# Start-up schedule of the graph-attention kernel reworked: projection and weighting of the last node group moved into chunk 0's product loop, across all five engines

A Trainium2 kernel in raw Bass, reviewed for correctness before it was run.

## The reference

~~~python
import numpy as np
import jax
import jax.numpy as jnp
def _softmax(x, axis=-1):
    return jax.nn.softmax(x, axis=axis)
def _gelu(x):
    return jax.nn.gelu(x, approximate=True)
def _silu(x):
    return jax.nn.silu(x)
def _sigmoid(x):
    return jax.nn.sigmoid(x)
def _layernorm(x, axis=-1, eps=1e-05):
    m = jnp.mean(x, axis=axis, keepdims=True)
    v = jnp.var(x, axis=axis, keepdims=True)
    return (x - m) / jnp.sqrt(v + eps)
def _scatter_add(tgt, idx, src, axis=0):
    return tgt.at[idx].add(src)
def _segment_sum(src, seg, n):
    return jax.ops.segment_sum(src, seg, n)
kernel_name = 'mk_adj_preln_d1_adj_r2_eeea70'
def setup_inputs(seed: int=0):
    np.random.seed(seed)
    _w = jnp.asarray
    def _rec_inputs():
        import jax
        import jax.numpy as jnp
        _gk = jax.random.key(seed)
        x = -0.0005207 + 1.001 * jax.random.normal(jax.random.fold_in(_gk, 1), (4096, 128), jnp.float32)
        _a = jax.random.bernoulli(jax.random.fold_in(_gk, 2), 0.00195312, (4096, 4096))
        adj = _a.astype(jnp.int32)
        return (x, adj)
    x, adj = _rec_inputs()
    def _L0_gnn_setup():
        import jax, jax.numpy as jnp
        import numpy as np
        ALPHA = 0.2
        MASK_VAL = -9000000000000000.0
        key = jax.random.key(seed)
        k1, k2, k3, k4 = jax.random.split(key, 4)
        N, Fin, Fout = (4096, 128, 128)
        h = jax.random.normal(k1, (N, Fin), dtype=jnp.float32)
        adj = jax.random.randint(k2, (N, N), 0, 2, dtype=jnp.int32)
        W = jax.random.normal(k3, (Fin, Fout), dtype=jnp.float32) * 0.06
        a = jax.random.normal(k4, (2 * Fout, 1), dtype=jnp.float32) * 0.06
        return {'h': h, 'adj': adj, 'W': W, 'a': a}
    _L0_gnn_all = _L0_gnn_setup()
    _L0_gnn_in = {k: v for k, v in _L0_gnn_all.items() if k in ('W', 'a')}
    del _L0_gnn_all
    return {'x': x, 'adj': adj, 'L0_gnn_W': _L0_gnn_in['W'], 'L0_gnn_a': _L0_gnn_in['a']}
def reference(x, adj, L0_gnn_W, L0_gnn_a):
    import jax
    import jax.numpy as jnp
    def _L0_gnn_ref(h, adj, W, a):
        import jax, jax.numpy as jnp
        import numpy as np
        ALPHA = 0.2
        MASK_VAL = -9000000000000000.0
        Fout = W.shape[1]
        Wh = h @ W
        a1, a2 = (a[:Fout, 0], a[Fout:, 0])
        e = (Wh @ a1)[:, None] + (Wh @ a2)[None, :]
        e = jnp.where(e > 0, e, ALPHA * e)
        e = jnp.where(adj > 0, e, MASK_VAL)
        attention = jax.nn.softmax(e, axis=1)
        h_prime = attention @ Wh
        return jax.nn.elu(h_prime)
    h = jnp.maximum(_layernorm(x, axis=-1), 0.0)
    x = x + _L0_gnn_ref(h, adj, L0_gnn_W, L0_gnn_a)
    return x
_drawn_inputs = setup_inputs
def setup_inputs(seed=0):
    import zlib
    import numpy as np
    out = dict(_drawn_inputs(seed))
    spreads = {}
    factors = {}
    for name, (base, spread) in spreads.items():
        noise = np.random.default_rng([zlib.crc32(name.encode()), seed]).standard_normal(out[name].shape)
        drawn = base * np.exp(spread * noise) if base else spread * noise
        out[name] = jnp.asarray(drawn.astype(out[name].dtype))
    for name, factor in factors.items():
        out[name] = (out[name] * factor).astype(out[name].dtype)
    return out
~~~

## The kernel before

This version passed the check below.

Parts that the change does not touch are left out, as marked.

~~~python
from contextlib import ExitStack
import math
import concourse.bass as bass
from concourse import mybir
ALU = mybir.AluOpType
ACT = mybir.ActivationFunctionType
AX = mybir.AxisListType
F32 = mybir.dt.float32
F16 = mybir.dt.float16
BF16 = mybir.dt.bfloat16
I32 = mybir.dt.int32
U32 = mybir.dt.uint32
U8 = mybir.dt.uint8
P = 128
BT = 4
BLOCK = BT * P
CT = 2 * BT
CHUNK = CT * P
EPS = 1e-5
ALPHA = 0.2
B = 1.0 - ALPHA
LOG_WEIGHT = 7.5 * math.log(2.0)
LOG_VALUE = 10.0 * math.log(2.0)
SEED = 2.0 ** -50
WEIGHT_RANGE = (0.6, 60000.0)
VALUE_SQUARES = 60000.0 ** 2
VALUE_RMS = 4.0
MASKED = 9e15
RING = 4
QUARTER = 32
WORDS = 4
PT = 3
def bass_graph_attention(nc: bass.Bass, x: bass.AP, adj: bass.AP, w: bass.AP, a: bass.AP, out: bass.AP):
    N, F = x.shape
    T = N // P
    NB = N // BLOCK
    G = NB // 2
    C = N // CHUNK
    U = NB
    SETS = C - 2
    ORDER = [[*range(U)] if c <= SETS else [4, 5, 0, 6, 1, 7, 2, 3] for c in range(C)]
    LOADS = [(0, u, None) for u in range(2)] + [(0, (u, u + 1), k) for u in (2, 4, 6) for k in range(2)]
    LOADS += [(1, (u, u + 1), k) for u in (0, 2, 4, 6) for k in range(2)] + [(SETS, (u, u + 1), k) for u in (0, 2) for k in range(2)]
    LOADS += [(c, None, h) for c in (SETS, SETS + 1) for h in range(4)]
    LOADS += [(SETS + 1, (u, u + 1), k) for u in (0, 2) for k in range(2)]
    SHARED = U + RING
    FILLED = [len([b for b in range(a % RING, a + 1, RING) if (LOADS[b][1] is None) == (LOADS[a][1] is None)]) for a in range(C * U)]
    V = F + 1
    W2 = F + 2
    VP = 160
    LO, HI = 0, 1
    BANKS = ((0, 3), (3, 6), (6, 8))
    assert F == P and w.shape == (F, F) and N == 4096
    x_v = x.rearrange("(b p q) f -> b p q f", p=P, q=BT)
    out_v = out.rearrange("(c b p q) f -> c p b q f", b=2, p=P, q=BT)
# ... lines 56 to 63 left out
    with ExitStack() as ctx:
        def sb(name, shape, dt):
            return ctx.enter_context(nc.sbuf_tensor(name, shape, dt))
        def ps(name, shape, dt):
            return ctx.enter_context(nc.psum_tensor(name, shape, dt))
        def sem(name):
            return ctx.enter_context(nc.semaphore(name))
# ... lines 71 to 146 left out
        PAIRS = {SETS: (0, 1), SETS + 1: (3, 2)}
# ... lines 148 to 150 left out
        def acc_bank(k):
            t0, t1 = BANKS[k]
            return acc[:, k, 0:(t1 - t0) * V].rearrange("p (t v) -> p t v", v=V)
        def projected(bank, n):
            return bank[:, 0:n * W2].rearrange("p (t f) -> p t f", f=W2)
        def group(g):
            return slice(g * CT, (g + 1) * CT)
        def turned_bank(b):
            return mask_t[:, 1, b % 2, :]
        def rows_of(c):
# ... lines 161 to 258 left out
        GEN_STEPS = 10
        OUT_DMAS = C - 1 + 3
        SP_QUARTERS, ACT_QUARTERS = (0, 1), (2, 3)
        MOVES = 4 * 4
# ... lines 263 to 269 left out
        def _(sp):
            def load_x(b):
                sp.dma_start(x_sb[:, b * BT:(b + 1) * BT, :], x_v[b]).then_inc(x_in[b], 16)
            def load_raw(at, k):
                c, u, h = LOADS[at]
                if h is None:
# ... lines 276 to 278 left out
            def load_set(at):
                c, _, h = LOADS[at]
                for k in SP_QUARTERS:
                    sp.dma_start(raw[k * QUARTER:(k + 1) * QUARTER, at % RING], adj_set[c, 1, h, k]).then_inc(set_in[at % RING], 16)
            def load_rows(c):
                sp.dma_start(rows_of(c).rearrange("p t f -> p (t f)"), x_lin[c]).then_inc(rows_in[c], 16)
            for b in range(4):
                load_x(b)
            load_raw(0, 0)
            for b in range(4, 6):
                load_x(b)
            load_raw(0, 1)
            for b in range(6, NB):
                load_x(b)
            for at in range(1, C * U):
                if LOADS[at][1] is None:
                    sp.wait_ge(act_bytes, 2 * (at - RING) + 1)
                    load_set(at)
                else:
                    for k in range(2 if at < SHARED else 1):
                        if (at, k) == (RING, 0):
                            sp.wait_ge(first_bytes, 1)
                        elif at >= RING:
                            sp.wait_ge(act_bytes, 2 * (at - RING) + (k if LOADS[at][2] is None else 1))
                        load_raw(at, k)
            sp.wait_ge(words_free, SETS * U * BT)
            sp.wait_ge(val_moved, MOVES)
# ... lines 306 to 330 left out
        def _(pool):
            nc.gpsimd.memset(ident[:], 0.0).then_inc(ident_ready, 1)
            pool.wait_ge(ident_ready, 1)
            nc.gpsimd.affine_select(out=ident[:], in_=ident[:], compare_op=ALU.not_equal, fill=1.0, base=0,
                                    pattern=[[-1, P]], channel_multiplier=1).then_inc(ident_ready, 1)
            pool.wait_ge(ident_ready, 2)
            nc.gpsimd.tensor_copy(ident_b[:], ident[:]).then_inc(ident_ready, 1)
            nc.gpsimd.memset(ones[:], 1.0)
            nc.gpsimd.memset(seed_row[:], SEED).then_inc(consts, 1)
            nc.gpsimd.memset(val_word[:, :, :, V // 2:VP // 2], 0.0).then_inc(pad_clear, 1)
            pool.sem_inc(hp_ready, 1)
            def inverse_deviation(i, t0, t1):
                pool.wait_ge(var_ready, i + 1)
                nc.gpsimd.tensor_tensor(half_rstd[:, t0:t1], var4[:, t0:t1], minus_half[:, 0:t1 - t0], ALU.pow).then_inc(rstd_ready, 1)
            def centre(b):
                pool.wait_ge(mean_in, b // 2 + 2)
                pool.wait_ge(ht_ps, b - 1)
                for q in range(2, BT):
                    t = b * BT + q
                    last = nc.gpsimd.tensor_scalar(hn[:, b % 2, q], x_sb[:, t], -2.0, twice[:, t:t + 1], ALU.mult, ALU.add)
                last.then_inc(hn_pool, 1)
            def weigh(g):
                pool.wait_ge(z_ready, 2)
                if g == 2:
                    pool.wait_ge(vl_first, 2)
                if g == 3:
                    pool.wait_ge(vl_ready, 1)
                nc.gpsimd.tensor_tensor(v32[:, g % 2], wh_sb[:, group(g), 0:F],
                                        dv[:, group(g)].unsqueeze(2).broadcast_to([P, CT, F]), ALU.mult).then_inc(v32_ready, 1)
                pool.wait_ge(vh_ready, g + 2)
                nc.gpsimd.tensor_tensor(val[:, group(g), 1, 0:F], v32[:, g % 2], val[:, group(g), 0, 0:F], ALU.subtract
                                        ).then_inc(vl_ready, 1)
            inverse_deviation(0, 0, BT)
            inverse_deviation(1, BT, CT)
            for g in range(1, G):
                centre(2 * g)
                centre(2 * g + 1)
                inverse_deviation(g + 1, g * CT, (g + 1) * CT)
            for g in range(1, G):
                weigh(g)
            pool.wait_ge(vl_ready, G - 1)
            total = v32[:, 0]
            nc.gpsimd.tensor_tensor(total, wh_sb[:, group(0), 0:F], wh_sb[:, group(1), 0:F], ALU.add).then_inc(wh_sum, 1)
            for g in range(2, G):
                pool.wait_ge(wh_sum, g - 1)
                nc.gpsimd.tensor_tensor(total, total, wh_sb[:, group(g), 0:F], ALU.add).then_inc(wh_sum, 1)
            for i, n in enumerate((4, 2, 1)):
                pool.wait_ge(wh_sum, G - 1 + i)
                nc.gpsimd.tensor_tensor(total[:, 0:n], total[:, 0:n], total[:, n:2 * n], ALU.add).then_inc(wh_sum, 1)
            def tail(c):
                pool.wait_ge(rz_ready, c + 1)
                nc.gpsimd.tensor_tensor(hp[:], num[:, :, 0:F], rz[:].unsqueeze(2).broadcast_to([P, CT, F]), ALU.mult
                                        ).then_inc(hp_ready, 1)
                pool.wait_ge(neg_ready, c + 1)
                nc.gpsimd.tensor_scalar(hp[:], hp[:], 0.0, -1.0, ALU.max, ALU.add).then_inc(pos_ready, 1)
                pool.wait_ge(pos_ready, c + 1)
                if c >= SETS:
                    pool.wait_ge(rows_in[c], 16)
                nc.gpsimd.tensor_tensor(hp[:], hp[:], rows_of(c), ALU.add).then_inc(sum_ready, 1)
                pool.wait_ge(sum_ready, c + 1)
                pool.wait_ge(ex_ready, c + 1)
                nc.gpsimd.tensor_tensor(rows_of(c), hp[:], neg[:], ALU.add).then_inc(res_ready, 1)
                pool.wait_ge(res_ready, c + 1)
            def move_values():
                pool.wait_ge(vl_ready, G - 1)
                pool.wait_ge(pad_ready, 2)
                pool.wait_ge(ht_ps, NB)
                moves = 0
                for k in range(4):
                    for m in range(4):
                        if moves:
                            pool.wait_ge(val_moved, moves)
                        moves += 1
                        nc.gpsimd.tensor_copy(val_set_u[k * QUARTER:(k + 1) * QUARTER, 4 * m:4 * m + 4],
                                              val_u[m * QUARTER:(m + 1) * QUARTER, (4 + k) * BT:(5 + k) * BT]).then_inc(val_moved, 1)
                pool.wait_ge(val_moved, MOVES)
            tail(0)
            move_values()
            for c in range(1, C - 1):
                tail(c)
            pool.wait_ge(rows_in[C - 1], 16)
            nc.gpsimd.tensor_scalar(hp[:], rows_of(C - 1), -1.0, None, ALU.add).then_inc(less_one, 1)
            pool.drain().then_inc(pool_done, 1)
        @block.scalar
        def _(act):
            act.dma_start(w_sb[:, 0:F], w).then_inc(w_in, 16)
            act.dma_start(a_sb[:], a.rearrange("(k o) e -> k (o e)", k=2)).then_inc(w_in, 16)
            act.wait_ge(consts, 6)
            nc.scalar.activation(warm[:], warm[:], ACT.Exp).then_inc(warm_ready, 1)
            def centre(b):
# ... lines 421 to 423 left out
                for q in range(2) if b >= 2 else range(2, BT):
                    t = b * BT + q
                    last = nc.scalar.activation(hn[:, b % 2, q], x_sb[:, t], ACT.Identity, scale=-2.0, bias=twice[:, t:t + 1])
                last.then_inc(hn_act, 1)
            def rectify(b):
                act.wait_ge(ht_ps, b + 1)
                if b >= 4:
                    act.wait_ge(wh_ps, 3 * (b // 2 - 2) + 3)
                nc.scalar.activation(h_t[:, b % 4], turned_bank(b), ACT.Relu, scale=-1.0).then_inc(ht_ready, 1)
            def exponentials(g0, g1):
                act.wait_ge(wh_ready, 3 * g1)
                tt = slice(g0 * CT, g1 * CT)
                f1, f2 = (wh_sb[:, tt, F + u] for u in range(2))
                for row, f, scale, bias in ((gq[:, 0, tt], f1, -B, log_weight), (gq[:, 1, tt], f2, B, log_weight),
                                            (dv[:, tt], f2, ALPHA, log_value)):
                    nc.scalar.activation(row, f, ACT.Exp, scale=scale, bias=bias[:, 0:1]).then_inc(exps_ready, 1)
            def high_values(g, t0, t1):
                if g == 0:
                    act.wait_ge(v32_first, t1 // BT)
                else:
                    act.wait_ge(v32_ready, g)
                nc.scalar.copy(val[:, g * CT + t0:g * CT + t1, 0, 0:F], v32[:, g % 2, t0:t1]).then_inc(vh_ready, 1)
            def to_bytes(c, u, k):
                at = LOADS.index((c, u, None))
                act.wait_ge(raw_in[at % RING][k], FILLED[at] * 16)
                nc.scalar.activation(mask[:, mask_slot(c, u), k * BT:(k + 1) * BT], raw[:, at % RING, k * BT:(k + 1) * BT], ACT.Sign,
                                     scale=1.0, bias=step_bias[:, 0:1]).then_inc(act_bytes, 1)
            def one_of_two_to_bytes(at, i):
                c, units, h = LOADS[at]
                u = units[i]
# ... lines 454 to 457 left out
                nc.scalar.activation(mask[:, mask_slot(c, u), h * BT:(h + 1) * BT], raw_two[at % RING][:, :, i * BLOCK:(i + 1) * BLOCK], ACT.Sign,
                                     scale=1.0, bias=step_bias[:, 0:1]).then_inc(act_bytes, 1)
            def two_to_bytes(at):
                one_of_two_to_bytes(at, 0)
                one_of_two_to_bytes(at, 1)
            def set_to_bytes(c, h):
                at = LOADS.index((c, None, h))
                act.wait_ge(set_in[at % RING], 64 * FILLED[at])
                for k in range(2):
                    if c == SETS:
                        act.wait_ge(mean_ps, 1)
                        act.wait_ge(wh_ps, 3 * G)
                    elif k == 0:
# ... lines 471 to 473 left out
                    nc.scalar.activation(pair_bytes[PAIRS[c][k]][:, :, h],
                                         raw[:, at % RING, :, k * 256:(k + 1) * 256].rearrange("p t (m x) -> p m t x", m=2), ACT.Sign,
                                         scale=1.0, bias=step_bias[:, 0:1]).then_inc(act_bytes, 1)
            def load_half(at):
                if SHARED <= at < C * U:
                    c, u, h = LOADS[at]
# ... lines 480 to 483 left out
                    else:
                        act.dma_start(raw_two[at % RING][:, 2:BT], rows_of_two(c, u, h)[:, 2:BT]).then_inc(raw_in[at % RING][1], 16)
            def row_copy(g, k):
                act.wait_ge(spread_ps, 2 * g + k + 1)
                if g < SETS:
                    nc.scalar.copy(g_row[:, g * CHUNK + k * 512:g * CHUNK + (k + 1) * 512], mask_t[:, 0, k, :] if g == 0 else aux
                                   ).then_inc(grow_ready, 1)
                else:
                    nc.scalar.copy(g_row[:, g * CHUNK:(g + 1) * CHUNK].rearrange("p (l q k h) -> p k l q h", l=2, q=BT, k=2)[:, k],
                                   aux.rearrange("p (q h l) -> p l q h", q=BT, l=2)).then_inc(grow_ready, 1)
            def square(g):
                if g == 0:
                    act.wait_ge(vh_ready, 2 + G - 1)
                    act.wait_ge(val_moved, MOVES)
                else:
# ... lines 499 to 504 left out
            act.wait_ge(wt_ps, 1)
            nc.scalar.copy(wa_t[:], aux[:, 0:W2]).then_inc(wt_ready, 1)
            rectify(0)
            act.wait_ge(wa_ps, 1)
            nc.scalar.copy(w_sb[:, F:W2], aux[:, F:W2]).then_inc(wa_ready, 1)
            rectify(1)
            centre(2)
# ... lines 512 to 514 left out
            rectify(3)
            row_copy(0, 0)
            row_copy(0, 1)
            high_values(0, 0, BT)
            to_bytes(0, 0, 1)
            centre(4)
            centre(5)
            rectify(4)
            rectify(5)
            high_values(0, BT, CT)
            centre(6)
            centre(7)
            to_bytes(0, 1, 0)
            rectify(6)
            rectify(7)
            to_bytes(0, 1, 1)
            exponentials(1, G)
            two_to_bytes(2)
            two_to_bytes(3)
            high_values(1, 0, CT)
            two_to_bytes(4)
            high_values(2, 0, CT)
            two_to_bytes(5)
            high_values(3, 0, CT)
            row_copy(1, 0)
            two_to_bytes(6)
            row_copy(1, 1)
            one_of_two_to_bytes(7, 0)
            row_copy(2, 0)
            one_of_two_to_bytes(7, 1)
            row_copy(2, 1)
            one_of_two_to_bytes(8, 0)
            row_copy(3, 0)
            one_of_two_to_bytes(8, 1)
            load_half(8 + RING)
            one_of_two_to_bytes(9, 0)
            row_copy(3, 1)
            one_of_two_to_bytes(9, 1)
            load_half(9 + RING)
            def tail(c):
                act.wait_ge(hp_ready, c + 2)
                nc.scalar.activation(neg[:], hp[:], ACT.Relu, scale=-1.0).then_inc(neg_ready, 1)
                act.wait_ge(neg_ready, c + 1)
                nc.scalar.activation(neg[:], neg[:], ACT.Exp, scale=-1.0).then_inc(ex_ready, 1)
            def store(c):
                act.wait_ge(res_ready, c + 1)
                if c < SETS:
                    act.dma_start(out_v[c].rearrange("p b q f -> p b (q f)"),
                                  rows_of(c).rearrange("p (b q) f -> p b (q f)", b=2)).then_inc(out_done, 16)
                else:
                    act.dma_start(out_lin[c], rows_of(c).rearrange("p t f -> p (t f)")).then_inc(out_done, 16)
            for at in range(U + 2, C * U):
                c, u, h = LOADS[at]
                if u is None:
                    set_to_bytes(c, h)
                else:
                    two_to_bytes(at)
                load_half(at + RING)
                if at == 13:
                    tail(0)
# ... lines 575 to 594 left out
            with act.If(act.value_load(general[0:1, 0:1], min_val=0, max_val=1) > 0):
                act.sem_inc(gen_row, 1)
                with act.Fori(0, T) as t:
                    act.wait_ge(gen_spread, t + 1)
                    nc.scalar.copy(f2_row[:, bass.ds(t * P, P)], acc[:, 1, 0:P]).then_inc(gen_row, 1)
                with act.Fori(0, T) as t:
                    act.wait_ge(gen_max, t + 1)
# ... lines 602 to 606 left out
        def _(dve):
            links = [0]
            def link(ins):
                links[0] += 1
                ins.then_inc(dve_chain, 1)
                dve.wait_ge(dve_chain, links[0])
            nc.vector.memset(log_weight[:], LOG_WEIGHT).then_inc(consts, 1)
            nc.vector.memset(log_value[:], LOG_VALUE).then_inc(consts, 1)
            nc.vector.memset(step_bias[:], -0.5).then_inc(consts, 1)
            nc.vector.memset(warm[:], 0.0).then_inc(consts, 1)
            nc.vector.memset(minus_half[:], -0.5).then_inc(consts, 1)
            def row_halves(b):
                dve.wait_ge(x_in[b], 16)
                for t in range(b * BT, (b + 1) * BT):
                    last = nc.vector.bn_stats(stats[:, t, :], x_sb[:, t, :])
                return last
            def moments(i, t0, t1):
                tt = slice(t0, t1)
                nc.vector.tensor_tensor(twice[:, tt], stats[:, tt, 1], stats[:, tt, 4], ALU.add).then_inc(mean_in, 1)
                link(nc.vector.tensor_tensor(apart[:, tt], stats[:, tt, 1], stats[:, tt, 4], ALU.subtract))
                nc.vector.scalar_tensor_tensor(spread_sq[:, tt], stats[:, tt, 2], F * EPS, stats[:, tt, 5], ALU.add, ALU.add)
# ... lines 628 to 630 left out
            def centre(b):
                dve.wait_ge(mean_in, b + 1)
                for q in range(2):
                    t = b * BT + q
                    last = nc.vector.tensor_scalar(hn[:, b % 2, q], x_sb[:, t], -2.0, twice[:, t:t + 1], ALU.mult, ALU.add)
                last.then_inc(hn_dve, 1)
            def keep_projected(g, k):
                t0, t1 = BANKS[k]
                tt = slice(g * CT + t0, g * CT + t1)
                dve.wait_ge(wh_ps, 3 * g + k + 1)
                dve.wait_ge(rstd_ready, g + 2 if g else 1 + (t1 > BT))
                nc.vector.tensor_tensor(wh_sb[:, tt], projected(acc[:, k, :], t1 - t0),
                                        half_rstd[:, tt].unsqueeze(2).broadcast_to([P, t1 - t0, W2]), ALU.mult).then_inc(wh_ready, 1)
            def make_words(g0, g1, exps):
                tt = slice(g0 * CT, g1 * CT)
                dve.wait_ge(exps_ready, exps - 1)
                link(nc.vector.tensor_scalar(gq_hi[:, :, tt].bitcast(U32), gq[:, :, tt].bitcast(U32), 0xFFFFE000, None,
                                             ALU.bitwise_and))
                nc.vector.tensor_copy(gq_word_h[:, :, tt, HI], gq_hi[:, :, tt]).then_inc(word_ready, 1)
                nc.vector.tensor_tensor(gq_word_h[:, :, tt, LO], gq[:, :, tt], gq_hi[:, :, tt], ALU.subtract).then_inc(word_ready, 1)
            def split_weights_sums(g0, g1, exps):
                tt = slice(g0 * CT, g1 * CT)
                dve.wait_ge(exps_ready, exps)
                dve.wait_ge(pad_clear, 1)
                link(nc.vector.tensor_copy(val[:, tt, 0, F], dv[:, tt]))
                nc.vector.tensor_tensor(val[:, tt, 1, F], dv[:, tt], val[:, tt, 0, F], ALU.subtract).then_inc(z_ready, 1)
                dve.wait_ge(word_ready, 4 if g0 else 2)
                nc.vector.tensor_copy(val_word[:, tt, 0, V // 2 + 1], gq_word[:, 1, tt]).then_inc(pad_ready, 1)
            def first_values(k):
                tt = slice(k * BT, (k + 1) * BT)
                dve.wait_ge(exps_ready, 3)
                nc.vector.tensor_tensor(v32[:, 0, tt], wh_sb[:, tt, 0:F], dv[:, tt].unsqueeze(2).broadcast_to([P, BT, F]), ALU.mult
                                        ).then_inc(v32_first, 1)
            def first_low_values(k):
                tt = slice(k * BT, (k + 1) * BT)
                dve.wait_ge(vh_ready, k + 1)
                nc.vector.tensor_tensor(val[:, tt, 1, 0:F], v32[:, 0, tt], val[:, tt, 0, 0:F], ALU.subtract).then_inc(vl_first, 1)
            def turn_set(c, i):
                m = ORDER[c][i] - 4
                if m == 0:
                    dve.wait_ge(act_bytes, 2 * LOADS.index((c, None, 3)) + 1)
                dve.wait_ge(words_ready, 4 * (c * U + i - 1))
                nc.vector.transpose(maskt_quads[:, i % 2].rearrange("p (t h r) -> p t h r", h=4, r=QUARTER),
# ... lines 674 to 706 left out
            for k in range(3):
                keep_projected(0, k)
            dve.wait_ge(raw_in[0][0], 16)
            nc.vector.tensor_scalar(mask[:, 0, 0:BT], raw[:, 0, 0:BT], 0, None, ALU.is_gt).then_inc(first_bytes, 1)
            make_words(0, 1, 3)
            first_values(0)
            split_weights_sums(0, 1, 3)
            row_halves(4)
            link(row_halves(5))
            moments(3, 2 * CT, 3 * CT)
            first_low_values(0)
            first_values(1)
            for k in range(3):
                keep_projected(1, k)
            row_halves(6)
            link(row_halves(7))
            moments(4, 3 * CT, 4 * CT)
            first_low_values(1)
            for k in range(3):
                keep_projected(2, k)
            dve.wait_ge(grow_ready, 2)
            weights(0, 0, 0)
            weights(0, 0, 1)
            for k in range(3):
                keep_projected(3, k)
            weights(0, 0, 2)
            weights(0, 0, 3)
            for u in range(1, U):
                for q in range(BT):
                    if (u, q) == (1, 2):
                        make_words(1, G, 6)
                        split_weights_sums(1, G, 6)
                        dve.wait_ge(word_ready, 4)
                    if (u, q) == (7, 2):
                        dve.wait_ge(mean_ps, 1)
                        dve.wait_ge(consts, 6)
                        nc.vector.tensor_scalar(seed_row[:, 0:F], aux[:, 0:F], SEED / N, None, ALU.mult).then_inc(mean_ready, 1)
                    weights(0, u, q)
            dve.wait_ge(mean_ready, 1)
            for c in range(1, C):
                dve.wait_ge(grow_ready, 2 * c + 2)
                for u in range(U):
                    for q in range(BT):
                        if q == BT - 1 and u < U - 1 and is_set(c, ORDER[c][u + 1]):
                            turn_set(c, u + 1)
                        if (u, q) == (0, 0) and is_set(c, ORDER[c][0]):
                            turn_set(c, 0)
                        weights(c, u, q)
# ... lines 755 to 757 left out
            W = 2 * T
# ... lines 759 to 791 left out
            with dve.If(dve.value_load(general[0:1, 0:1], min_val=0, max_val=1) > 0):
# ... lines 793 to 795 left out
                with dve.Fori(0, T) as t:
# ... lines 797 to 810 left out
                    then(nc.vector.tensor_reduce(row_max[:, 0:1], score, AX.X, ALU.max))
                    nc.vector.tensor_scalar(row_max[:, 1:2], row_max[:, 0:1], -1.0, None, ALU.mult).then_inc(gen_max, 1)
                    for half in range(2):
                        dve.wait_ge(gen_turned, 2 * t + half + 1)
                        nc.vector.tensor_copy(keep[:, half * N // 2:(half + 1) * N // 2].rearrange("p (b j) -> p b j", j=512),
                                              acc[:]).then_inc(gen_copied, 1)
                    dve.wait_ge(gen_exp, t + 1)
                    then(nc.vector.reciprocal(row_sum[:, 1:2], row_sum[:, 0:1]))
                    dve.wait_ge(gen_prod, t + 1)
                    then(nc.vector.tensor_scalar(hp_tile, mask_t[:, 1, 1, 0:F], row_sum[:, 1:2], None, ALU.mult))
                    nc.vector.tensor_scalar(neg_tile, hp_tile, 0.0, None, ALU.min).then_inc(gen_neg, 1)
                    then(nc.vector.tensor_scalar(pos_tile, hp_tile, 0.0, None, ALU.max))
                    then(nc.vector.tensor_tensor(pos_tile, pos_tile, x_tile, ALU.add))
                    dve.wait_ge(gen_elu, t + 1)
                    assert step[0] == GEN_STEPS
                    nc.vector.scalar_tensor_tensor(res_tile, neg_tile, -1.0, pos_tile, ALU.add, ALU.add).then_inc(gen_res, 1)
        @block.tensor
        def _(pe):
            pe.wait_ge(ident_ready, 3)
            pe.wait_ge(consts, 6)
            def turn_x(b):
                pe.wait_ge(hn_act, b + 1)
                if b < 2:
                    pe.wait_ge(hn_dve, b + 1)
                else:
                    pe.wait_ge(hn_pool, b - 1)
                    pe.wait_ge(ht_ready, b - 1)
                for q in range(BT):
                    last = nc.tensor.transpose(turned_bank(b)[:, q * P:(q + 1) * P], hn[:, b % 2, q], ident[:])
                last.then_inc(ht_ps, 1)
            def project(g, k):
                t0, t1 = BANKS[k]
                pe.wait_ge(ht_ready, 2 * g + 1 + (t1 > BT))
                if g >= 1:
                    pe.wait_ge(wh_ready, 3 * (g - 1) + k + 1)
                bank = projected(acc[:, k, :], PT)
                for t in range(t0, t1):
                    last = nc.tensor.matmul(bank[:, t - t0], h_t[:, (2 * g + t // BT) % 4, (t % BT) * P:(t % BT + 1) * P], w_sb[:],
                                            start=True, stop=True)
                last.then_inc(wh_ps, 1)
            def spread_words(g, k):
                pe.wait_ge(word_ready, 4 if g else 2)
                bank = mask_t[:, 0, k, :] if g == 0 else aux
                for q in range(BT):
                    t = g * CT + k * BT + q
                    last = nc.tensor.transpose(bank[:, q * P:(q + 1) * P], gq_word[:, 0, t:t + 1].broadcast_to([P, P]), ident[:])
                last.then_inc(spread_ps, 1)
            def turn(c, i):
# ... lines 859 to 870 left out
            def product(c, i, q):
# ... lines 872 to 874 left out
                if is_set(c, ORDER[c][i]):
                    pe.wait_ge(val_moved, MOVES)
                v = value_tile(c, i, q)
                for t in range(CT):
                    if first and t % PT == 0:
                        if c == 0:
                            pe.wait_ge(wh_ready, 3 * (G - 1) + t // PT + 1)
                        else:
                            pe.wait_ge(acc_free, 3 * (c - 1) + t // PT + 1)
                    high = words_h[:, q, t * P:(t + 1) * P, HI]
                    low = words_h[:, q, t * P:(t + 1) * P, LO]
                    nc.tensor.matmul(acc_tile(t), high, v[:, 0, 0:V], start=first and t % PT == 0, stop=False, skip_group_check=True)
                    nc.tensor.matmul(acc_tile(t), high, v[:, 1, 0:V], start=False, stop=False, skip_group_check=True)
                    last = nc.tensor.matmul(acc_tile(t), low, v[:, 0, 0:V], start=False, stop=False, skip_group_check=True)
                    if (i, q) == (U - 1, BT - 1) and t in (2, 5):
                        last.then_inc(acc_done, 1)
                last.then_inc(words_free, 1)
# ... lines 892 to 916 left out
            nc.tensor.transpose(aux[:, 0:F], w_sb[:, 0:F], ident[:])
            nc.tensor.transpose(aux[:, F:W2], a_sb[:], ident[0:2, 0:2]).then_inc(wt_ps, 1)
            keep_awake(2)
            pe.wait_ge(wt_ready, 1)
            nc.tensor.matmul(aux[:, F:W2], wa_t[:, 0:F], wa_t[:, F:W2], start=True, stop=True).then_inc(wa_ps, 1)
            turn_x(1)
            pe.wait_ge(wa_ready, 1)
            for k in range(3):
                project(0, k)
            keep_awake(4)
            turn_x(2)
            turn_x(3)
            keep_awake(2)
            spread_words(0, 0)
            spread_words(0, 1)
            for k in range(3):
                project(1, k)
            turn_x(4)
            turn_x(5)
            pe.wait_ge(grow_ready, 2)
            pe.wait_ge(first_bytes, 1)
            turn(0, 0)
            for k in range(3):
                project(2, k)
            turn_x(6)
            turn_x(7)
            for k in range(3):
                project(3, k)
            for u in range(U):
                if u == 0:
                    pe.wait_ge(z_ready, 1)
                if u == 2:
                    pe.wait_ge(z_ready, 2)
                if u < 2:
                    pe.wait_ge(vl_first, u + 1)
                elif u % 2 == 0:
                    pe.wait_ge(vl_ready, u // 2)
                if u == U - 1:
                    turn_ahead(0, u)
                for q in range(BT):
                    product(0, u, q)
                    if q == 1 and u < U - 1:
                        if u == 0:
                            pe.wait_ge(ht_ready, NB)
                        turn(0, u + 1)
                    if u in (3, 4, 5) and q % 2 == 0:
                        i = 2 * (u - 3) + q // 2
                        if i >= 1:
                            pe.wait_ge(grow_ready, 2 + i)
                        spread_words(1 + i // 2, i % 2)
                    if (u, q) == (6, 3):
                        pe.wait_ge(grow_ready, 2 * G)
                        pe.wait_ge(wh_sum, G + 2)
                        nc.tensor.matmul(aux[:, 0:F], ones[:].broadcast_to([P, P]), v32[:, 0, 0], start=True, stop=True
                                         ).then_inc(mean_ps, 1)
            for c in range(1, C):
                for u in range(U):
                    if (c, u) == (C - 1, U - 1):
                        last_product()
                    else:
                        late = (c, u) == (C - 1, 1)
                        if not late:
                            turn_ahead(c, u)
                        for q in range(BT):
                            product(c, u, q)
                            if late and q == 1:
                                turn_ahead(c, u)
            pe.wait_ge(check_ready, 1)
            pe.wait_ge(mean_ready, 1)
            nc.tensor.matmul(aux[0:1, 0:2], ones[:], check[:], start=True, stop=True).then_inc(check_ps, 1)
            pe.wait_ge(general_ready, 1)
            with pe.If(pe.value_load(general[0:1, 0:1], min_val=0, max_val=1) > 0):
                for t in range(T):
                    pe.wait_ge(gen_row, t + 1)
                    nc.tensor.transpose(acc[:, 1, 0:P], wh_sb[:, t, F + 1:W2].broadcast_to([P, P]), ident[:]).then_inc(gen_spread, 1)
                pe.wait_ge(gen_row, T + 1)
                with pe.Fori(0, T) as t:
# ... lines 994 to 1005 left out
_INS = ['x', 'adj', 'L0_gnn_W', 'L0_gnn_a']
_OUTS = [((4096, 128), 'float32')]
def kernel(**inputs):
# ... lines 1009 to 1014 left out
    for name in _INS:
        a = _np.ascontiguousarray(inputs[name])
        arrays[f"in_{name}_dram"] = a
        args.append(nc.dram_tensor(f"in_{name}_dram", a.shape, _mybir.dt.from_np(a.dtype), kind="ExternalInput").ap())
    for i, (shape, dtype) in enumerate(_OUTS):
        dt = _mybir.dt.from_np(_np.dtype(dtype))
        args.append(nc.dram_tensor(f"out_{i}_dram", shape, dt, kind="ExternalOutput").ap())
# ... lines 1022 to 1026 left out
~~~

## The change

The change starts chunk 0's attention products before the last group of 1024 nodes has been normalised and projected. Group 3's transposes and projections go through the `aux` PSUM bank, so `acc` is free once group 2 is projected. Adjacency units 2 and 3 of chunk 0 load as single units, part of the first value split moves from the Vector engine to GpSimd, and the exponentials and words are made in three batches instead of two. The row spread for chunk 3 is deferred into chunk 1.

~~~diff
--- before.py
+++ after.py
@@ -38,9 +38,9 @@
     C = N // CHUNK
     U = NB
     SETS = C - 2
     ORDER = [[*range(U)] if c <= SETS else [4, 5, 0, 6, 1, 7, 2, 3] for c in range(C)]
-    LOADS = [(0, u, None) for u in range(2)] + [(0, (u, u + 1), k) for u in (2, 4, 6) for k in range(2)]
+    LOADS = [(0, u, None) for u in range(4)] + [(0, (u, u + 1), k) for u in (4, 6) for k in range(2)]
     LOADS += [(1, (u, u + 1), k) for u in (0, 2, 4, 6) for k in range(2)] + [(SETS, (u, u + 1), k) for u in (0, 2) for k in range(2)]
     LOADS += [(c, None, h) for c in (SETS, SETS + 1) for h in range(4)]
     LOADS += [(SETS + 1, (u, u + 1), k) for u in (0, 2) for k in range(2)]
     SHARED = U + RING
@@ -287,11 +287,13 @@
             load_raw(0, 0)
             for b in range(4, 6):
                 load_x(b)
             load_raw(0, 1)
+            load_raw(1, 0)
+            load_raw(1, 1)
             for b in range(6, NB):
                 load_x(b)
-            for at in range(1, C * U):
+            for at in range(2, C * U):
                 if LOADS[at][1] is None:
                     sp.wait_ge(act_bytes, 2 * (at - RING) + 1)
                     load_set(at)
                 else:
@@ -348,10 +350,20 @@
                 for q in range(2, BT):
                     t = b * BT + q
                     last = nc.gpsimd.tensor_scalar(hn[:, b % 2, q], x_sb[:, t], -2.0, twice[:, t:t + 1], ALU.mult, ALU.add)
                 last.then_inc(hn_pool, 1)
+            def first_values(k):
+                tt = slice(k * BT, (k + 1) * BT)
+                pool.wait_ge(z_ready, 1)
+                nc.gpsimd.tensor_tensor(v32[:, 0, tt], wh_sb[:, tt, 0:F], dv[:, tt].unsqueeze(2).broadcast_to([P, BT, F]), ALU.mult
+                                        ).then_inc(v32_first, 1)
+            def first_low_values(k):
+                tt = slice(k * BT, (k + 1) * BT)
+                pool.wait_ge(vh_ready, k + 1)
+                pool.wait_ge(vl_first, k)
+                nc.gpsimd.tensor_tensor(val[:, tt, 1, 0:F], v32[:, 0, tt], val[:, tt, 0, 0:F], ALU.subtract).then_inc(vl_first, 1)
             def weigh(g):
-                pool.wait_ge(z_ready, 2)
+                pool.wait_ge(z_ready, 2 if g < 3 else 3)
                 if g == 2:
                     pool.wait_ge(vl_first, 2)
                 if g == 3:
                     pool.wait_ge(vl_ready, 1)
@@ -361,14 +373,20 @@
                 nc.gpsimd.tensor_tensor(val[:, group(g), 1, 0:F], v32[:, g % 2], val[:, group(g), 0, 0:F], ALU.subtract
                                         ).then_inc(vl_ready, 1)
             inverse_deviation(0, 0, BT)
             inverse_deviation(1, BT, CT)
-            for g in range(1, G):
+            def centre_group(g):
                 centre(2 * g)
                 centre(2 * g + 1)
                 inverse_deviation(g + 1, g * CT, (g + 1) * CT)
-            for g in range(1, G):
-                weigh(g)
+            centre_group(1)
+            first_values(1)
+            centre_group(2)
+            first_low_values(1)
+            weigh(1)
+            weigh(2)
+            centre_group(3)
+            weigh(3)
             pool.wait_ge(vl_ready, G - 1)
             total = v32[:, 0]
             nc.gpsimd.tensor_tensor(total, wh_sb[:, group(0), 0:F], wh_sb[:, group(1), 0:F], ALU.add).then_inc(wh_sum, 1)
             for g in range(2, G):
@@ -392,9 +410,9 @@
                 nc.gpsimd.tensor_tensor(rows_of(c), hp[:], neg[:], ALU.add).then_inc(res_ready, 1)
                 pool.wait_ge(res_ready, c + 1)
             def move_values():
                 pool.wait_ge(vl_ready, G - 1)
-                pool.wait_ge(pad_ready, 2)
+                pool.wait_ge(pad_ready, 3)
                 pool.wait_ge(ht_ps, NB)
                 moves = 0
                 for k in range(4):
                     for m in range(4):
@@ -428,9 +446,9 @@
             def rectify(b):
                 act.wait_ge(ht_ps, b + 1)
                 if b >= 4:
                     act.wait_ge(wh_ps, 3 * (b // 2 - 2) + 3)
-                nc.scalar.activation(h_t[:, b % 4], turned_bank(b), ACT.Relu, scale=-1.0).then_inc(ht_ready, 1)
+                nc.scalar.activation(h_t[:, b % 4], turned_bank(b) if b < 6 else aux, ACT.Relu, scale=-1.0).then_inc(ht_ready, 1)
             def exponentials(g0, g1):
                 act.wait_ge(wh_ready, 3 * g1)
                 tt = slice(g0 * CT, g1 * CT)
                 f1, f2 = (wh_sb[:, tt, F + u] for u in range(2))
@@ -521,37 +539,42 @@
             centre(5)
             rectify(4)
             rectify(5)
             high_values(0, BT, CT)
+            to_bytes(0, 1, 0)
+            to_bytes(0, 1, 1)
+            exponentials(1, 3)
+            to_bytes(0, 2, 0)
+            to_bytes(0, 2, 1)
+            high_values(1, 0, CT)
+            to_bytes(0, 3, 0)
+            to_bytes(0, 3, 1)
+            high_values(2, 0, CT)
+            two_to_bytes(4)
             centre(6)
             centre(7)
-            to_bytes(0, 1, 0)
+            one_of_two_to_bytes(5, 0)
             rectify(6)
+            one_of_two_to_bytes(5, 1)
             rectify(7)
-            to_bytes(0, 1, 1)
-            exponentials(1, G)
-            two_to_bytes(2)
-            two_to_bytes(3)
-            high_values(1, 0, CT)
-            two_to_bytes(4)
-            high_values(2, 0, CT)
-            two_to_bytes(5)
+            two_to_bytes(6)
+            one_of_two_to_bytes(7, 0)
+            exponentials(3, G)
+            one_of_two_to_bytes(7, 1)
+            row_copy(1, 0)
             high_values(3, 0, CT)
-            row_copy(1, 0)
-            two_to_bytes(6)
+            one_of_two_to_bytes(8, 0)
             row_copy(1, 1)
-            one_of_two_to_bytes(7, 0)
-            row_copy(2, 0)
-            one_of_two_to_bytes(7, 1)
-            row_copy(2, 1)
-            one_of_two_to_bytes(8, 0)
-            row_copy(3, 0)
             one_of_two_to_bytes(8, 1)
             load_half(8 + RING)
             one_of_two_to_bytes(9, 0)
-            row_copy(3, 1)
+            row_copy(2, 0)
             one_of_two_to_bytes(9, 1)
             load_half(9 + RING)
+            one_of_two_to_bytes(10, 0)
+            row_copy(2, 1)
+            one_of_two_to_bytes(10, 1)
+            load_half(10 + RING)
             def tail(c):
                 act.wait_ge(hp_ready, c + 2)
                 nc.scalar.activation(neg[:], hp[:], ACT.Relu, scale=-1.0).then_inc(neg_ready, 1)
                 act.wait_ge(neg_ready, c + 1)
@@ -562,10 +585,12 @@
                     act.dma_start(out_v[c].rearrange("p b q f -> p b (q f)"),
                                   rows_of(c).rearrange("p (b q) f -> p b (q f)", b=2)).then_inc(out_done, 16)
                 else:
                     act.dma_start(out_lin[c], rows_of(c).rearrange("p t f -> p (t f)")).then_inc(out_done, 16)
-            for at in range(U + 2, C * U):
+            for at in range(U + 3, C * U):
                 c, u, h = LOADS[at]
+                if at in (14, 16):
+                    row_copy(3, (at - 14) // 2)
                 if u is None:
                     set_to_bytes(c, h)
                 else:
                     two_to_bytes(at)
@@ -638,9 +663,9 @@
                 t0, t1 = BANKS[k]
                 tt = slice(g * CT + t0, g * CT + t1)
                 dve.wait_ge(wh_ps, 3 * g + k + 1)
                 dve.wait_ge(rstd_ready, g + 2 if g else 1 + (t1 > BT))
-                nc.vector.tensor_tensor(wh_sb[:, tt], projected(acc[:, k, :], t1 - t0),
+                nc.vector.tensor_tensor(wh_sb[:, tt], projected(acc[:, k, :] if g < 3 else aux, t1 - t0),
                                         half_rstd[:, tt].unsqueeze(2).broadcast_to([P, t1 - t0, W2]), ALU.mult).then_inc(wh_ready, 1)
             def make_words(g0, g1, exps):
                 tt = slice(g0 * CT, g1 * CT)
                 dve.wait_ge(exps_ready, exps - 1)
@@ -653,9 +678,9 @@
                 dve.wait_ge(exps_ready, exps)
                 dve.wait_ge(pad_clear, 1)
                 link(nc.vector.tensor_copy(val[:, tt, 0, F], dv[:, tt]))
                 nc.vector.tensor_tensor(val[:, tt, 1, F], dv[:, tt], val[:, tt, 0, F], ALU.subtract).then_inc(z_ready, 1)
-                dve.wait_ge(word_ready, 4 if g0 else 2)
+                dve.wait_ge(word_ready, 2 * (exps // 3))
                 nc.vector.tensor_copy(val_word[:, tt, 0, V // 2 + 1], gq_word[:, 1, tt]).then_inc(pad_ready, 1)
             def first_values(k):
                 tt = slice(k * BT, (k + 1) * BT)
                 dve.wait_ge(exps_ready, 3)
@@ -714,35 +739,38 @@
             row_halves(4)
             link(row_halves(5))
             moments(3, 2 * CT, 3 * CT)
             first_low_values(0)
-            first_values(1)
             for k in range(3):
                 keep_projected(1, k)
-            row_halves(6)
-            link(row_halves(7))
-            moments(4, 3 * CT, 4 * CT)
-            first_low_values(1)
-            for k in range(3):
-                keep_projected(2, k)
             dve.wait_ge(grow_ready, 2)
             weights(0, 0, 0)
             weights(0, 0, 1)
             for k in range(3):
-                keep_projected(3, k)
+                keep_projected(2, k)
             weights(0, 0, 2)
             weights(0, 0, 3)
             for u in range(1, U):
                 for q in range(BT):
-                    if (u, q) == (1, 2):
-                        make_words(1, G, 6)
-                        split_weights_sums(1, G, 6)
-                        dve.wait_ge(word_ready, 4)
-                    if (u, q) == (7, 2):
-                        dve.wait_ge(mean_ps, 1)
-                        dve.wait_ge(consts, 6)
-                        nc.vector.tensor_scalar(seed_row[:, 0:F], aux[:, 0:F], SEED / N, None, ALU.mult).then_inc(mean_ready, 1)
+                    if (u, q) == (1, 1):
+                        make_words(1, 3, 6)
+                        split_weights_sums(1, 3, 6)
+                    if (u, q) == (1, 3):
+                        row_halves(6)
+                    if (u, q) == (2, 1):
+                        link(row_halves(7))
+                    if (u, q) == (2, 3):
+                        dve.wait_ge(vl_ready, 2)
+                        moments(4, 3 * CT, 4 * CT)
+                    if u == 5 and q < 3:
+                        keep_projected(3, q)
+                    if (u, q) == (5, 3):
+                        make_words(3, G, 9)
+                        split_weights_sums(3, G, 9)
                     weights(0, u, q)
+            dve.wait_ge(mean_ps, 1)
+            dve.wait_ge(consts, 6)
+            nc.vector.tensor_scalar(seed_row[:, 0:F], aux[:, 0:F], SEED / N, None, ALU.mult).then_inc(mean_ready, 1)
             dve.wait_ge(mean_ready, 1)
             for c in range(1, C):
                 dve.wait_ge(grow_ready, 2 * c + 2)
                 for u in range(U):
@@ -833,24 +861,28 @@
                 if b < 2:
                     pe.wait_ge(hn_dve, b + 1)
                 else:
                     pe.wait_ge(hn_pool, b - 1)
-                    pe.wait_ge(ht_ready, b - 1)
+                    pe.wait_ge(ht_ready, b - 1 if b < 7 else b)
+                bank = turned_bank(b) if b < 6 else aux
                 for q in range(BT):
-                    last = nc.tensor.transpose(turned_bank(b)[:, q * P:(q + 1) * P], hn[:, b % 2, q], ident[:])
+                    last = nc.tensor.transpose(bank[:, q * P:(q + 1) * P], hn[:, b % 2, q], ident[:])
                 last.then_inc(ht_ps, 1)
             def project(g, k):
                 t0, t1 = BANKS[k]
                 pe.wait_ge(ht_ready, 2 * g + 1 + (t1 > BT))
-                if g >= 1:
+                if g == 3:
+                    pe.wait_ge(ht_ready, NB)
+                    pe.wait_ge(wh_ready, 3 * g + k)
+                elif g >= 1:
                     pe.wait_ge(wh_ready, 3 * (g - 1) + k + 1)
-                bank = projected(acc[:, k, :], PT)
+                bank = projected(acc[:, k, :] if g < 3 else aux, PT)
                 for t in range(t0, t1):
                     last = nc.tensor.matmul(bank[:, t - t0], h_t[:, (2 * g + t // BT) % 4, (t % BT) * P:(t % BT + 1) * P], w_sb[:],
                                             start=True, stop=True)
                 last.then_inc(wh_ps, 1)
             def spread_words(g, k):
-                pe.wait_ge(word_ready, 4 if g else 2)
+                pe.wait_ge(word_ready, (2, 4, 4, 6)[g])
                 bank = mask_t[:, 0, k, :] if g == 0 else aux
                 for q in range(BT):
                     t = g * CT + k * BT + q
                     last = nc.tensor.transpose(bank[:, q * P:(q + 1) * P], gq_word[:, 0, t:t + 1].broadcast_to([P, P]), ident[:])
@@ -877,9 +909,9 @@
                 v = value_tile(c, i, q)
                 for t in range(CT):
                     if first and t % PT == 0:
                         if c == 0:
-                            pe.wait_ge(wh_ready, 3 * (G - 1) + t // PT + 1)
+                            pe.wait_ge(wh_ready, 3 * 2 + t // PT + 1)
                         else:
                             pe.wait_ge(acc_free, 3 * (c - 1) + t // PT + 1)
                     high = words_h[:, q, t * P:(t + 1) * P, HI]
                     low = words_h[:, q, t * P:(t + 1) * P, LO]
@@ -930,43 +962,47 @@
             spread_words(0, 0)
             spread_words(0, 1)
             for k in range(3):
                 project(1, k)
-            turn_x(4)
-            turn_x(5)
             pe.wait_ge(grow_ready, 2)
             pe.wait_ge(first_bytes, 1)
             turn(0, 0)
+            turn_x(4)
+            turn_x(5)
             for k in range(3):
                 project(2, k)
-            turn_x(6)
-            turn_x(7)
-            for k in range(3):
-                project(3, k)
             for u in range(U):
                 if u == 0:
                     pe.wait_ge(z_ready, 1)
                 if u == 2:
                     pe.wait_ge(z_ready, 2)
+                if u == 6:
+                    pe.wait_ge(z_ready, 3)
                 if u < 2:
                     pe.wait_ge(vl_first, u + 1)
                 elif u % 2 == 0:
                     pe.wait_ge(vl_ready, u // 2)
                 if u == U - 1:
                     turn_ahead(0, u)
                 for q in range(BT):
                     product(0, u, q)
-                    if q == 1 and u < U - 1:
+                    if q == (1 if u else 2) and u < U - 1:
                         if u == 0:
-                            pe.wait_ge(ht_ready, NB)
+                            pe.wait_ge(ht_ready, 6)
                         turn(0, u + 1)
-                    if u in (3, 4, 5) and q % 2 == 0:
-                        i = 2 * (u - 3) + q // 2
-                        if i >= 1:
+                    if u == 3 and q % 2 == 0:
+                        turn_x(6 + q // 2)
+                    if u == 4 and q < 3:
+                        project(3, q)
+                    if u in (5, 6) and q % 2 == 0:
+                        i = 2 * (u - 5) + q // 2
+                        if i == 0:
+                            pe.wait_ge(wh_ready, 3 * G)
+                        else:
                             pe.wait_ge(grow_ready, 2 + i)
                         spread_words(1 + i // 2, i % 2)
-                    if (u, q) == (6, 3):
-                        pe.wait_ge(grow_ready, 2 * G)
+                    if (u, q) == (7, 2):
+                        pe.wait_ge(grow_ready, 6)
                         pe.wait_ge(wh_sum, G + 2)
                         nc.tensor.matmul(aux[:, 0:F], ones[:].broadcast_to([P, P]), v32[:, 0, 0], start=True, stop=True
                                          ).then_inc(mean_ps, 1)
             for c in range(1, C):
@@ -978,8 +1014,14 @@
                         if not late:
                             turn_ahead(c, u)
                         for q in range(BT):
                             product(c, u, q)
+                            if c == 1 and u in (1, 2) and q == 1:
+                                if u == 1:
+                                    pe.wait_ge(mean_ready, 1)
+                                else:
+                                    pe.wait_ge(grow_ready, 7)
+                                spread_words(3, u - 1)
                             if late and q == 1:
                                 turn_ahead(c, u)
             pe.wait_ge(check_ready, 1)
             pe.wait_ge(mean_ready, 1)
~~~

## The check

The check is the build for the chip, then a run in the instruction-level simulator with its race detector on. The run must end, and the outputs must be finite and agree with the reference within bounds. The ways it can end:

A. it passes
B. a data race: two accesses to the same memory (SBUF, PSUM or DRAM) that nothing orders, a PSUM bank conflict among them
C. a semaphore race: a wait that different increments can meet, or an increment or clear that is not ordered with a wait and can change what the wait sees
D. deadlock or hang: instructions wait on each other for ever, whether the build finds the cycle, the simulator stops, or the run times out
E. NaN or inf turns up in an output or on the way
F. wrong values: finite, but they differ from the reference by more than the check allows
G. a read of memory that was never written or still holds another tile's data, or an access out of bounds
H. the build refuses the kernel: no space, an operand or instruction that the hardware rules do not allow, or a check of the builder such as low-precision accumulation
I. the chip stops the program with an error

## The review, before the run

**`aux` (least trusted).** It now carries a long chain of tenants, each of which must be read before the next write.
- `turn_x(6)` writes it. The last earlier reader shown is the `w_sb[:, F:W2]` copy, closed by `wa_ready`.
- `turn_x(7)` waits `ht_ready` 7, so `rectify(6)` has read.
- `project(3, 0)` waits `ht_ready` 8, so `rectify(7)` has read. `project(3, 1)` and `project(3, 2)` wait `wh_ready` 10 and 11, one `keep_projected(3, ·)` each.
- The first `spread_words(1, 0)` waits `wh_ready` 12. The next three wait `grow_ready` 3, 4 and 5.
- The mean product waits `grow_ready` 6, `spread_words(3, 0)` waits `mean_ready` 1, and `spread_words(3, 1)` waits `grow_ready` 7.
- The final check product follows `check_ready`. The Vector engine should signal it only after waiting `grow_ready` 8 for c = 3.

Width is fine: 3 × 130 = 390 of 512 columns.

**`acc` and `mask_t`.** Only groups 0 to 2 project into `acc`. Chunk 0's first products wait `3 * 2 + t // PT + 1` = 7, 8, 9, one per bank. `turn(0, 1)` overwrites `mask_t[:, 1]`, whose last readers are `rectify(4)` and `rectify(5)`; `ht_ready` 6 covers both. `turn(0, 0)` still follows `grow_ready` 2.

**Semaphores now incremented by two engines.**
- `v32_first`: the Vector engine gives 1. GpSimd gives 2 only after `z_ready` 1, which the Vector engine raises later in its own order. The Scalar engine's wait for 1 cannot be met by the wrong increment.
- `vl_first`: GpSimd waits `vl_first` ≥ 1 before adding its own.

**Counts.**
- `exps_ready` reaches 3, 6, 9 and `word_ready` 2, 4, 6. `2 * (exps // 3)` and `(2, 4, 4, 6)[g]` match these.
- `z_ready` and `pad_ready` reach 3. `weigh(3)`, unit 6 and `move_values` wait for 3.
- The dropped `dve.wait_ge(word_ready, 4)` is repeated inside `split_weights_sums`.
- `act_bytes` stays at 2·at and 2·at+1 in the new Scalar order, so SP's refill waits remain exact. Loads 1 to 3 are first fills, and loads 6 and 7 wait for 5 and 7.

**`v32`, `hn`, `h_t`.** `weigh(2)` reuses `v32[:, 0]` after `vl_first` 2. `weigh(3)` reuses slot 1 after `vl_ready` 1. `rectify(6)` and `rectify(7)` reuse `h_t` slots 2 and 3 after `wh_ps` 6. `hn` keeps its `ht_ps` waits.

**Deadlock.**
- The Vector engine at (2,3) waits `vl_ready` 2. That needs Scalar's `high_values(2)`, which needs loads 2 and 3, `exponentials(1, 3)` (`wh_ready` 9) and `z_ready` 2 from (1,1). All come earlier.
- `centre(6)` then needs `mean_in` 5 from that same place. `turn_x(6)` sits in unit 3, and `turn(0, 4)` needs bytes 10, issued before `rectify(6)`.
- At (5,0) to (5,2) the Vector engine takes projections that PE issues after products (4,0) to (4,2). PE's `turn(0, 5)` precedes `project(3, 1)`, so each side advances.
- `exponentials(3, G)` waits `wh_ready` 12, reached before the word making at (5,3).
- In chunk 1, PE stops at (2,1) for `row_copy(3, 0)`, which sits behind `tail(0)` at load 13. `tail(0)` needs `rz_ready` 1 from the Vector engine's evacuation of chunk 0. Chunk 1's first products need `acc_free`, and there are four word slots, so `acc` must be emptied before weights (1,1,0). The reciprocal presumably follows at once; its line is not shown.

**Hidden code.** `turn` and `load_raw` must accept `(0, 2, None)` and `(0, 3, None)`. The single-unit form already existed for units 0 and 1. If `turn` still waited for 6 on unit 2, that would only be conservative. Units 2 and 3 appear to be the first users of their mask slots.

**Numerics and dtypes.** The same fp32 operations run on the same operands. GpSimd's new instructions have the form `weigh` already uses and touch no PSUM.

Chances: A 82%, B 6%, C 2%, D 5%, E 1%, F 1%, G 1%, H 2%, I 0%.

Forecast: A.

## The result

The version passed the check. It also gave the right result on a Trainium2 chip.

## Which parts matter

Each of these was run through the same check:

- the change without its part at lines 718 to 839 (from `first_values(1)`) of the kernel before: failed with a data race ("RaceCondition: Single-core race (core 0) / WRITE(second) without proper synchronization with prior op WRITE(second) which is Pool instruction #19, but this WRITE is only synchronized with Pool instructions through #17. / Prior Instruction I-251 :  PL TensorTensor wait:S[z_ready]>=1 out=[dt.float32@second_set+2560:[[4096, 128], [1, 512]]] in=[dt.float32@wh_sb_set+520:[[4160, 128], [130, 4], [1, 128]], dt.float32@dv_set+4:[[32, 128], [1, 4], [0, 128]]] op=AluOpType.mult  update:S[v32_first]++1")
- the change without its part at lines 939 to 982 (from `for k in range(3):`) of the kernel before: deadlocked ("DeadlockException: Deadlock detected! / simulate(): machine quiescent with 5 timeline(s) still parked — deadlock: /   core 0 I-1593: parked on SemWait { wait: SyncWait { sync_type: semaphore, id: 151, ant_name: Some("ht_ready"), wait_mode: sem_ge_imm, wait_value: Some(5), wait_reg: None }, receive_overhead_ns: 12 }")

## Why

The full version passed the check and gave the right result on a Trainium2 chip. What follows says which lines carry the order.

**`aux`.** Each new tenant waits for the last reader of the one before.
- `turn_x(7)` waits for `ht_ready` 7, so `rectify(6)` has read. `project(3, 0)` waits `pe.wait_ge(ht_ready, NB)`, which is 8.
- `pe.wait_ge(wh_ready, 3 * g + k)` gives 10 and 11 for the next two banks. Each count means that one more `keep_projected(3, ·)` has read.
- The first `spread_words(1, 0)` waits for `wh_ready` 12, and the next three wait for `grow_ready` 3, 4 and 5.
- The mean product waits for `grow_ready` 6. The two spreads of group 3 wait for `mean_ready` 1 and `grow_ready` 7.

A `ht_ready`, `wh_ready` or `grow_ready` bound one lower in this chain would let PE overwrite `aux` before its reader (not run).

**`acc`.** Group 3 no longer projects into it. The first products of chunk 0 therefore wait for `3 * 2 + t // PT + 1`, which is 7, 8 and 9. With the old bound of 10, PE would stop in unit 0. `wh_ready` 10 comes from the Vector engine at (5, 0), which needs the earlier units' products first (not run).

**`v32[:, 0]`.** The Vector engine now fills tiles 0 to 3 and GpSimd fills tiles 4 to 7. The first left-out run keeps GpSimd's `first_values(1)` and restores the Vector engine's old main sequence, which also calls `first_values(1)`. It failed with a data race. The prior write printed there has `wh_sb_set+520`, that is 4 × 130, and `dv_set+4`. It increments `v32_first`, so it is GpSimd's write of tiles 4 to 7. The tool text does not print the later write; the Vector engine's duplicate is the reading that fits. That run also restores the old `turn_x` body and the old keep and word schedule, so it does not isolate a single line.

**Shared semaphores.** GpSimd adds the second `v32_first` only after `pool.wait_ge(z_ready, 1)`, and the Vector engine raises `z_ready` after its own `v32_first`. GpSimd adds the second `vl_first` after `pool.wait_ge(vl_first, k)` with k = 1. The wait for 1 therefore cannot be met by the wrong engine.

**PE order.** In the second left-out run the parked wait is `ht_ready` 5. The part starts at the loop over `project(2, k)`. If it includes the re-inserted `turn_x(4)` and `turn_x(5)` just above, while their removal before `turn(0, 0)` stays, neither is issued anywhere.
- The waiter is `project(2, 0)` on PE, which needs 2 × 2 + 1 = 5.
- The holder would be `rectify(4)` on the Scalar engine. It waits for `ht_ps` 5, and only the missing `turn_x(4)` supplies that.

The message names no engine and prints one of five parked timelines, so this stays an inference. On that reading, the transposes must precede the projection. It does not test the interleaving of units 3 to 6.

**Units 4 and 5.** PE issues `turn(0, 5)` at (4, 1), ahead of `project(3, 1)` and `project(3, 2)`. `project(3, 2)` waits for `wh_ready` 11, which the Vector engine gives at (5, 1) after `weights(0, 5, 0)`, and those weights presumably need `turn(0, 5)` (their body is left out). On that reading, issuing that turn after `project(3, 2)` would close a cycle (not run). In the same way, keeping `ht_ready` NB in unit 0 would make PE wait for its own `turn_x(7)` in unit 3 (not run).

**Not settled.** Nothing shown tells what `dve.wait_ge(vl_ready, 2)` before `moments(4, …)` protects. The bodies of `turn`, `load_raw` and `weights`, and the mask slots, are left out. No time is given, so whether the new schedule is faster is open.

## On a chip

The chip run is reported as right, so what remains open is other timings: the many cross-engine hand-offs of `aux` and `acc` were seen right in the runs reported, not under every DMA and engine delay. The Trainium skill's page "PSUM — Partial Sum Buffer" says that the hardware does not arbitrate two engines on one bank and quadrant, so an unordered hand-off could give wrong data or an error there. The waits traced in the code are the reason to expect none.

## The review in hindsight

The forecast of A was right. Two steps decided it. One was the list of `aux` tenants with a numbered wait between each pair, from `ht_ready` 7 through `wh_ready` 10 to 12 to `grow_ready` 7.

The other was the trip-by-trip trace of PE against the Vector engine: "PE's `turn(0, 5)` precedes `project(3, 1)`, so each side advances." That is a place where the new interleaving could have closed a cycle.

The section on semaphores raised by two engines checked that GpSimd's half of the first group follows the Vector engine's half. The first left-out run does not test that order: with the Vector engine's old sequence restored, GpSimd's write of tiles 4 to 7 of `v32` raced with a later write, most likely the Vector engine's duplicate.

Several of the steps that rest on lines left out were marked as such, for example the reciprocal after chunk 0 and the order behind `check_ready`. No run contradicts them, and no real flaw shows.

## What to carry to other kernels

When work moves from one engine to another, check that the old engine's copy is gone: the run that restored the old Vector engine sequence beside GpSimd's new one ended in a data race on the shared buffer. When producers are moved within one engine's program, check that each still comes before the first wait on its count; the run with part of the PE order put back parked for ever on `ht_ready` 5. When a PSUM bank gets new tenants, list them in issue order and, wherever another engine reads between two of them, require a wait that covers the last reader, directly or through another engine's signal, since the skill's PSUM page says that the hardware does not arbitrate.
